# A change to a kernel

A Trainium2 kernel in Tile for eight cores. Each change is traced through the code before it is run; then its result is given, and at the end why.

## The reference

~~~python
import numpy as np
import jax
import jax.numpy as jnp
def _softmax(x, axis=-1):
    return jax.nn.softmax(x, axis=axis)
def _gelu(x):
    return jax.nn.gelu(x, approximate=True)
def _silu(x):
    return jax.nn.silu(x)
def _sigmoid(x):
    return jax.nn.sigmoid(x)
def _layernorm(x, axis=-1, eps=1e-05):
    m = jnp.mean(x, axis=axis, keepdims=True)
    v = jnp.var(x, axis=axis, keepdims=True)
    return (x - m) / jnp.sqrt(v + eps)
def _scatter_add(tgt, idx, src, axis=0):
    return tgt.at[idx].add(src)
def _segment_sum(src, seg, n):
    return jax.ops.segment_sum(src, seg, n)
kernel_name = 'mk_xattn_ffn_d1_seqx_r2_4c7ecb'
def setup_float32(seed: int=0):
    np.random.seed(seed)
    _w = jnp.asarray
    def _rec_inputs():
        import jax
        import jax.numpy as jnp
        _rk = jax.random.key(0)
        x = 7.22e-05 + 1 * jax.random.normal(jax.random.fold_in(_rk, 1), (16, 512, 512), jnp.float32)
        _lenS = 512 - jax.random.randint(jax.random.fold_in(_rk, 7), (16,), 0, max(1, 512 // 4) + 1, jnp.int32)
        _lenS2 = 77 - jax.random.randint(jax.random.fold_in(_rk, 8), (16,), 0, max(1, 77 // 4) + 1, jnp.int32)
        _ctx_1024P = jax.random.normal(jax.random.fold_in(_rk, 11), (16, 16, 512), jnp.float32)
        _ctx_1024c = jax.random.dirichlet(jax.random.fold_in(_rk, 511), 0.3 * jnp.ones((16,), jnp.float32), (16, 77))
        _ctx_1024t = jnp.einsum('bsk,bkd->bsd', _ctx_1024c, _ctx_1024P)
        _ctx_1024t = _ctx_1024t * jax.lax.rsqrt(jnp.mean(jnp.square(_ctx_1024t)) + 1e-12) * 0.953939
        ctx_1024 = -0.000514642 + 1.00011 * (_ctx_1024t + 0.3 * jax.random.normal(jax.random.fold_in(_rk, 611), (16, 77, 512), jnp.float32))
        return (x, ctx_1024)
    x, ctx_1024 = _rec_inputs()
    def _L0_xattn_setup():
        import jax, jax.numpy as jnp
        import numpy as np
        B, L_ENC, L_DEC, D = (16, 256, 128, 512)
        key = jax.random.key(0)
        k1, k2, k3, k4, k5, k6 = jax.random.split(key, 6)
        encoder_hc = jax.random.normal(k1, (B, L_ENC, D), dtype=jnp.float32)
        decoder_hq = jax.random.normal(k2, (B, L_DEC, D), dtype=jnp.float32)
        w_sim = jax.random.normal(k3, (3 * D,), dtype=jnp.float32) * 0.02
        b_sim = jax.random.normal(k4, (1,), dtype=jnp.float32) * 0.02
        W_qv = jax.random.normal(k5, (4 * D, D), dtype=jnp.float32) * 0.02
        b_qv = jax.random.normal(k6, (D,), dtype=jnp.float32) * 0.02
        return {'encoder_hc': encoder_hc, 'decoder_hq': decoder_hq, 'w_sim': w_sim, 'b_sim': b_sim, 'W_qv': W_qv, 'b_qv': b_qv}
    _L0_xattn_all = _L0_xattn_setup()
    _L0_xattn_in = {k: v for k, v in _L0_xattn_all.items() if k in ('w_sim', 'b_sim', 'W_qv', 'b_qv')}
    del _L0_xattn_all
    def _L0_ffn_setup():
        import jax, jax.numpy as jnp
        import numpy as np
        B, S, D_MODEL, D_FF = (4, 1024, 512, 2048)
        def _quantum_transform(hidden, theta, w_real, w_imag):
            imag = w_imag * jnp.sin(theta + hidden * 0.1)
            quantum_phase = jnp.cos(theta) * w_real + jnp.sin(theta) * w_imag
            return hidden + quantum_phase * imag * 0.1
        key = jax.random.key(0)
        ks = jax.random.split(key, 8)
        return {'x': jax.random.normal(ks[0], (B, S, D_MODEL), dtype=jnp.float32), 'W1': jax.random.normal(ks[1], (D_MODEL, D_FF), dtype=jnp.float32) * (1.0 / np.sqrt(D_MODEL)), 'b1': jnp.zeros((D_FF,), dtype=jnp.float32), 'quantum_phases': jax.random.normal(ks[2], (D_FF,), dtype=jnp.float32) * (2.0 * np.pi), 'quantum_weights_real': jax.random.normal(ks[3], (D_FF,), dtype=jnp.float32) * 0.1, 'quantum_weights_imag': jax.random.normal(ks[4], (D_FF,), dtype=jnp.float32) * 0.1, 'W2': jax.random.normal(ks[5], (D_FF, D_MODEL), dtype=jnp.float32) * (1.0 / np.sqrt(D_FF)), 'b2': jnp.zeros((D_MODEL,), dtype=jnp.float32)}
    _L0_ffn_all = _L0_ffn_setup()
    _L0_ffn_in = {k: v for k, v in _L0_ffn_all.items() if k in ('W1', 'b1', 'quantum_phases', 'quantum_weights_real', 'quantum_weights_imag', 'W2', 'b2')}
    del _L0_ffn_all
    return {'x': x, 'ctx_1024': ctx_1024, 'L0_xattn_w_sim': _L0_xattn_in['w_sim'], 'L0_xattn_b_sim': _L0_xattn_in['b_sim'], 'L0_xattn_W_qv': _L0_xattn_in['W_qv'], 'L0_xattn_b_qv': _L0_xattn_in['b_qv'], 'L0_ffn_W1': _L0_ffn_in['W1'], 'L0_ffn_b1': _L0_ffn_in['b1'], 'L0_ffn_quantum_phases': _L0_ffn_in['quantum_phases'], 'L0_ffn_quantum_weights_real': _L0_ffn_in['quantum_weights_real'], 'L0_ffn_quantum_weights_imag': _L0_ffn_in['quantum_weights_imag'], 'L0_ffn_W2': _L0_ffn_in['W2'], 'L0_ffn_b2': _L0_ffn_in['b2']}
def reference_float32(x, ctx_1024, L0_xattn_w_sim, L0_xattn_b_sim, L0_xattn_W_qv, L0_xattn_b_qv, L0_ffn_W1, L0_ffn_b1, L0_ffn_quantum_phases, L0_ffn_quantum_weights_real, L0_ffn_quantum_weights_imag, L0_ffn_W2, L0_ffn_b2):
    import jax
    import jax.numpy as jnp
    def _L0_xattn_ref(encoder_hc, decoder_hq, w_sim, b_sim, W_qv, b_qv):
        import jax, jax.numpy as jnp
        import numpy as np
        B, L_ENC, L_DEC, D = (16, 256, 128, 512)
        d = encoder_hc.shape[-1]
        w1, w2, w3 = (w_sim[:d], w_sim[d:2 * d], w_sim[2 * d:])
        Sim = (encoder_hc @ w1)[:, :, None] + (decoder_hq @ w2)[:, None, :] + jnp.einsum('bid,bjd->bij', encoder_hc * w3, decoder_hq) + b_sim[0]
        A = jax.nn.softmax(Sim, axis=2)
        hq_hat = jnp.einsum('bij,bjd->bid', A, decoder_hq)
        Batt = jax.nn.softmax(jnp.max(Sim, axis=2), axis=1)
        hc_bar = jnp.einsum('bi,bid->bd', Batt, encoder_hc)[:, None, :]
        hc_hat = jnp.broadcast_to(hc_bar, encoder_hc.shape)
        feats = jnp.concatenate([encoder_hc, hq_hat, encoder_hc * hq_hat, encoder_hc * hc_hat], axis=-1)
        hcq = feats @ W_qv + b_qv
        return hcq
    def _L0_ffn_ref(x, W1, b1, quantum_phases, quantum_weights_real, quantum_weights_imag, W2, b2):
        import jax, jax.numpy as jnp
        import numpy as np
        B, S, D_MODEL, D_FF = (4, 1024, 512, 2048)
        def _quantum_transform(hidden, theta, w_real, w_imag):
            imag = w_imag * jnp.sin(theta + hidden * 0.1)
            quantum_phase = jnp.cos(theta) * w_real + jnp.sin(theta) * w_imag
            return hidden + quantum_phase * imag * 0.1
        hidden = jnp.einsum('bsd,df->bsf', x, W1) + b1
        q = _quantum_transform(hidden, quantum_phases, quantum_weights_real, quantum_weights_imag)
        act = jax.nn.relu(q)
        return jnp.einsum('bsf,fd->bsd', act, W2) + b2
    x = x + _L0_xattn_ref(_layernorm(x, axis=-1), ctx_1024, L0_xattn_w_sim, L0_xattn_b_sim, L0_xattn_W_qv, L0_xattn_b_qv)
    x = x + _L0_ffn_ref(_layernorm(x, axis=-1), L0_ffn_W1, L0_ffn_b1, L0_ffn_quantum_phases, L0_ffn_quantum_weights_real, L0_ffn_quantum_weights_imag, L0_ffn_W2, L0_ffn_b2)
    return x
_drawn_inputs = setup_float32
def setup_float32(seed=0):
    import zlib
    import numpy as np
    out = dict(_drawn_inputs(seed))
    spreads = {'L0_ffn_b1': (0.0, 0.1), 'L0_ffn_b2': (0.0, 0.1)}
    factors = {'L0_xattn_b_qv': 3.124,
     'L0_ffn_quantum_phases': 8.0,
     'L0_ffn_quantum_weights_real': 41.652,
     'L0_ffn_quantum_weights_imag': 8.0}
    for name, (base, spread) in spreads.items():
        noise = np.random.default_rng([zlib.crc32(name.encode()), seed]).standard_normal(out[name].shape)
        drawn = base * np.exp(spread * noise) if base else spread * noise
        out[name] = jnp.asarray(drawn.astype(out[name].dtype))
    for name, factor in factors.items():
        out[name] = (out[name] * factor).astype(out[name].dtype)
    return out
def setup_inputs():
    return {k: jnp.asarray(v).astype(jnp.bfloat16) for k, v in setup_float32(0).items()}
def reference(**inputs):
    out = reference_float32(**{k: v.astype(jnp.float32) for k, v in inputs.items()})
    return jax.tree.map(lambda v: v.astype(jnp.bfloat16), out)
~~~

## The kernel

This version passes the check below.

~~~python
import math
import concourse.tile as tile
from concourse import bass, mybir
from concourse.libnrt import (
    PhysicalAddress,
    get_dma_mask_from_physical,
    logical_to_physical_core_id,
)
from concourse.masks import make_identity
BF = mybir.dt.bfloat16
F32 = mybir.dt.float32
I32 = mybir.dt.int32
I16 = mybir.dt.int16
ALU = mybir.AluOpType
ACTF = mybir.ActivationFunctionType
AX = mybir.AxisListType
NB = 2
S = 512
D = 512
J = 77
F = 2048
T = 4
K = 4
M = 16
EPS = 1e-5
TURN = 65536.0
UNIT = TURN / (2.0 * math.pi)
RAD = (2.0 * math.pi / TURN) * (1.0 - 3e-7)
def input_shard_spec():
    c = ("core_a", "core_b", "hbm")
    return {"x": (c, None, None), "ctx_1024": (c, None, None)}
def kernel(tc, ins, outs):
    nc = tc.nc
    x, ctx = ins["x"], ins["ctx_1024"]
    out = outs[0]
    w_sim, b_qv = ins["L0_xattn_w_sim"], ins["L0_xattn_b_qv"]
    W_qv, W1, W2 = ins["L0_xattn_W_qv"], ins["L0_ffn_W1"], ins["L0_ffn_W2"]
    b1, b2 = ins["L0_ffn_b1"], ins["L0_ffn_b2"]
    th, wr, wi = (
        ins["L0_ffn_quantum_phases"],
        ins["L0_ffn_quantum_weights_real"],
        ins["L0_ffn_quantum_weights_imag"],
    )
    from contextlib import ExitStack
    es = ExitStack()
    const = es.enter_context(tc.tile_pool(name="const", bufs=1))
    wk = es.enter_context(tc.tile_pool(name="wk", bufs=2))
    ff = es.enter_context(tc.tile_pool(name="ff", bufs=4))
    ps_h = es.enter_context(tc.tile_pool(name="ps_h", bufs=3, space=bass.MemoryType.PSUM))
    ps_a = es.enter_context(tc.tile_pool(name="ps_a", bufs=3, space=bass.MemoryType.PSUM))
    ps_t = es.enter_context(tc.tile_pool(name="ps_t", bufs=2, space=bass.MemoryType.PSUM))
    groups = [[(i, 0, D)] for i in range(7)]
    groups += [[(7, 0, D // 2)], [(7, D // 2, D)]]
    land = [
        nc.dram_tensor(f"land{g}", [8, len(p), 128, p[0][2] - p[0][1]], BF)
        for g, p in enumerate(groups)
    ]
    with es, tc.collective(
        replica_groups=[list(range(8))], shared_outs=[a[:] for a in land], sems=len(groups)
    ) as cc:
        xs = [const.tile([128, T, D], BF, name=f"xs{b}") for b in range(NB)]
        hq = [const.tile([J, D], BF, name=f"hq{b}") for b in range(NB)]
        wq = const.tile([128, 4, K, D], BF, name="wq")
        w1 = const.tile([128, K, F], BF, name="w1")
        w2 = const.tile([128, M, D], BF, name="w2")
        prm = const.tile([64, 128], BF, name="prm")
        wsr = const.tile([12, 128], BF, name="wsr")
        b2t = const.tile([128, D], BF, name="b2t")
        hqWs = [const.tile([J + 1, D], BF, name=f"hqW{b}") for b in range(NB)]
        ATs = [const.tile([J + 1, S], BF, name=f"AT{b}") for b in range(NB)]
        xv = [x[b].rearrange("(t p) d -> p t d", p=128) for b in range(NB)]
        for t in range(T):
            nc.sync.dma_start(out=xs[0][:, t, :], in_=xv[0][:, t, :])
            if t == 1:
                nc.sync.dma_start(out=hq[0][:], in_=ctx[0])
                nc.sync.dma_start(
                    out=wsr[:], in_=w_sim.rearrange("(m p) -> m p", p=128)
                )
        nc.sync.dma_start(out=xs[1][:], in_=xv[1])
        nc.sync.dma_start(out=hq[1][:], in_=ctx[1])
        wqv = W_qv.rearrange("(g k p) n -> p g k n", g=4, p=128)
        nc.sync.dma_start(out=wq[:, 1], in_=wqv[:, 1])
        for g in (2, 3, 0):
            nc.sync.dma_start(out=wq[:, g], in_=wqv[:, g])
        w1v = W1.rearrange("(k p) f -> p k f", p=128)
        for q in range(4):
            nc.sync.dma_start(
                out=w1[:, :, q * 512 : (q + 1) * 512],
                in_=w1v[:, :, q * 512 : (q + 1) * 512],
            )
        w2v = W2.rearrange("(m p) n -> p m n", p=128)
        for q in range(4):
            nc.sync.dma_start(
                out=w2[:, q * 4 : (q + 1) * 4, :], in_=w2v[:, q * 4 : (q + 1) * 4, :]
            )
        ident = const.tile([128, 128], BF, name="ident")
        make_identity(nc, ident[:])
        ones = const.tile([128, 512], BF, name="ones")
        nc.vector.memset(ones[:], 1.0)
        mhalf = const.tile([128, T], F32, name="mhalf")
        nc.vector.memset(mhalf[:], -0.5)
        def late_loads():
            for b in range(NB):
                nc.gpsimd.memset(ATs[b][:], 1.0)
                nc.gpsimd.dma_start(out=hqWs[b][J : J + 1, :], in_=b_qv[:].unsqueeze(0))
            for i, v in enumerate((th, wr, wi, b1)):
                nc.gpsimd.dma_start(
                    out=prm[16 * i : 16 * i + 16, :],
                    in_=v.rearrange("(m p) -> m p", p=128),
                )
            nc.gpsimd.dma_start(out=b2t[:], in_=b2[:].partition_broadcast(128))
        warm = ps_h.tile([128, S], F32, name="warm", tag="h")
        for i in range(6):
            nc.tensor.matmul(
                warm[:], lhsT=ones[:, 0:128], rhs=ones[:], start=True, stop=True
            )
        wcol = const.tile([128, 12], F32, name="wcol")
        w2c = const.tile([128, K], BF, name="w2c")
        def sim_params():
            pw = ps_t.tile([128, 12], BF, name="pw", tag="tp")
            nc.tensor.transpose(pw[:], wsr[:], ident[:12, :12])
            nc.scalar.copy(wcol[:], pw[:])
            nc.scalar.copy(w2c[:], pw[:, 4:8])
        prmT = const.tile([128, 64], F32, name="prmT")
        phb = const.tile([128, M], F32, name="phb")
        gg = const.tile([128, M], F32, name="gg")
        b1T = prmT[:, 48:64]
        sc = const.tile([128, 2 * M], F32, name="sc")
        phs = const.tile([128, 2 * M], I32, name="phs")
        def ffn_params():
            pp = ps_t.tile([128, 64], BF, name="pp", tag="tp")
            nc.tensor.transpose(pp[:], prm[:], ident[:64, :64])
            nc.vector.tensor_copy(prmT[:], pp[:])
            thT = prmT[:, 0:M]
            ph = phs[:].rearrange("p (a m) -> p a m", a=2)
            nc.gpsimd.tensor_scalar(
                ph[:, 0], thT, UNIT, 0.0, op0=ALU.mult, op1=ALU.add
            )
            nc.gpsimd.tensor_scalar(
                ph[:, 1], thT, UNIT, TURN / 4, op0=ALU.mult, op1=ALU.add
            )
            ph16 = phs[:].bitcast(I16)[:, 0 : 4 * M : 2]
            phf = const.tile([128, M], F32, name="phf")
            nc.gpsimd.tensor_copy(phf[:], ph16[:, 0:M])
            nc.gpsimd.tensor_scalar_mul(phb[:], b1T, 0.1 * UNIT)
            nc.gpsimd.tensor_add(phb[:], phb[:], phf[:])
        def ffn_gain():
            wrT, wiT = prmT[:, M : 2 * M], prmT[:, 2 * M : 3 * M]
            ph16 = phs[:].bitcast(I16)[:, 0 : 4 * M : 2]
            nc.scalar.activation(sc[:], ph16, ACTF.Sin, scale=RAD)
            g2 = const.tile([128, M], F32, name="g2")
            nc.gpsimd.tensor_mul(gg[:], sc[:, M : 2 * M], wrT)
            nc.gpsimd.tensor_mul(g2[:], sc[:, 0:M], wiT)
            nc.gpsimd.tensor_add(gg[:], gg[:], g2[:])
            nc.gpsimd.tensor_mul(gg[:], gg[:], wiT)
            nc.gpsimd.tensor_scalar_mul(gg[:], gg[:], 0.1)
        def rstd(mv, rs, a, b):
            ve = wk.tile([128, T], F32, name="ve")
            nc.gpsimd.tensor_scalar_add(ve[:, a:b], mv[:, a:b, 1], EPS)
            nc.gpsimd.tensor_tensor(
                rs[:, a:b], ve[:, a:b], mhalf[:, a:b], op=ALU.pow
            )
        def stats(mv, ts, src):
            sts = []
            for t in ts:
                st_ = wk.tile([128, 6], F32, name="st_")
                nc.vector.bn_stats(st_[:], src(t))
                sts.append(st_)
            for t, st_ in zip(ts, sts):
                nc.vector.bn_aggr(mv[:, t, :], st_[:])
        def evac(eng, dst, src):
            if eng is nc.scalar:
                nc.scalar.copy(dst, src)
            else:
                eng.tensor_copy(dst, src)
        def transpose_in(src, dst, t, eng, alt=False):
            pool, tag = (ps_h, "h") if alt else (ps_t, "tp")
            tp = pool.tile([128, K, 128], BF, name="tp", tag=tag)
            for k in range(K):
                nc.tensor.transpose(
                    tp[:, k, :], src[:, k * 128 : (k + 1) * 128], ident[:]
                )
            evac(eng, dst[:, :, t * 128 : (t + 1) * 128], tp[:])
        st = [dict() for _ in range(NB)]
        for b in range(NB):
            q = st[b]
            for n, shape, dt in (
                ("mv", [128, T, 2], F32),
                ("rs", [128, T], F32),
                ("xn", [128, T, D], BF),
                ("xnT", [128, K, S], BF),
                ("hqT", [128, K, J], BF),
                ("G", [128, K, J], BF),
                ("srow", [1, T, J], BF),
                ("nmx", [128, T], F32),
                ("ex", [128, T, J], BF),
                ("rsum", [128, T], F32),
                ("An", [128, T, J], BF),
                ("e", [128, T], BF),
                ("ngm", [128, 1], F32),
                ("hcs", [128, K], F32),
                ("Wp", [128, K, D], BF),
                ("z", [128, K, S], BF),
                ("x1", [128, T, D], F32),
                ("mv2", [128, T, 2], F32),
                ("rs2", [128, T], F32),
                ("xn2T", [128, K, S], BF),
            ):
                q[n] = const.tile(shape, dt, name=f"{n}{b}")
        def tok_stats(b, ts):
            stats(st[b]["mv"], ts, lambda t: xs[b][:, t, :])
        def tok_rstd(b, a, e):
            rstd(st[b]["mv"], st[b]["rs"], a, e)
        def tok_apply(b, t):
            mv, rs, xn = (st[b][n] for n in ("mv", "rs", "xn"))
            nc.vector.tensor_scalar(
                xn[:, t, :],
                xs[b][:, t, :],
                mv[:, t, 0:1],
                rs[:, t : t + 1],
                op0=ALU.subtract,
                op1=ALU.mult,
            )
        def tok_T(b, t, eng, alt=False):
            transpose_in(st[b]["xn"][:, t, :], st[b]["xnT"], t, eng, alt)
        def ctx_side(b):
            hqT, G, srow = (st[b][n] for n in ("hqT", "G", "srow"))
            hp = ps_t.tile([128, K, J + 1], BF, name="hp", tag="tp")
            for k in range(K):
                nc.tensor.transpose(
                    hp[:, k, 0:J], hq[b][:, k * 128 : (k + 1) * 128], ident[:J, :J]
                )
            nc.scalar.copy(hqT[:], hp[:, :, 0:J])
            for k in range(K):
                nc.scalar.activation(
                    G[:, k, :],
                    hp[:, k, 0:J],
                    ACTF.Identity,
                    scale=wcol[:, 8 + k : 9 + k],
                    bias=wcol[:, k : k + 1],
                )
            sp = ps_h.tile([1, J], F32, name="sp", tag="h")
            for k in range(K):
                nc.tensor.matmul(
                    sp[:],
                    lhsT=w2c[:, k : k + 1],
                    rhs=hqT[:, k, :],
                    start=(k == 0),
                    stop=(k == K - 1),
                )
            nc.scalar.copy(srow[:], sp[:].unsqueeze(1).to_broadcast([1, T, J]))
        def ctx_w2(b):
            hw = ps_h.tile([J, D], F32, name="hw", tag="h")
            for k in range(K):
                nc.tensor.matmul(
                    hw[:],
                    lhsT=st[b]["hqT"][:, k, :],
                    rhs=wq[:, 1, k, :],
                    start=(k == 0),
                    stop=(k == K - 1),
                )
            nc.scalar.copy(hqWs[b][0:J, :], hw[:])
        def simil(b):
            G, srow, xnT, nmx = (st[b][n] for n in ("G", "srow", "xnT", "nmx"))
            sim = ps_h.tile([128, T, 128], F32, name="sim", tag="h")
            nc.tensor.matmul(
                sim[:, :, 0:J], lhsT=ones[0:1, 0:128], rhs=srow[:],
                start=True, stop=False,
            )
            for t in range(T):
                for k in range(K):
                    nc.tensor.matmul(
                        sim[:, t, 0:J],
                        lhsT=xnT[:, k, t * 128 : (t + 1) * 128],
                        rhs=G[:, k, :],
                        start=False,
                        stop=(t == T - 1 and k == K - 1),
                    )
            st[b]["sim"] = sim
        def smax(b):
            sim, nmx, ex, rsum = (st[b][n] for n in ("sim", "nmx", "ex", "rsum"))
            nc.vector.tensor_reduce(
                nmx[:], sim[:, :, 0:J], axis=AX.X, op=ALU.max, negate=True
            )
            for t in range(T):
                nc.scalar.activation(
                    ex[:, t, :],
                    sim[:, t, 0:J],
                    ACTF.Exp,
                    bias=nmx[:, t : t + 1],
                    accum_out=rsum[:, t : t + 1],
                )
        def gmax(b):
            m1 = wk.tile([128, 1], BF, name="m1")
            nc.vector.tensor_reduce(m1[:], st[b]["nmx"][:], axis=AX.X, op=ALU.min)
            mp = ps_t.tile([1, 128], BF, name="mp", tag="tp")
            nc.tensor.transpose(mp[:], m1[:], ident[:])
            st[b]["mp"] = mp
        def gmax2(b):
            mg = wk.tile([1, 1], BF, name="mg")
            nc.vector.tensor_reduce(mg[:], st[b]["mp"][:], axis=AX.X, op=ALU.min)
            mb = ps_t.tile([128, 1], F32, name="mb", tag="tp")
            nc.tensor.matmul(
                mb[:], lhsT=ones[0:1, 0:128], rhs=mg[:], start=True, stop=True
            )
            nc.vector.tensor_copy(st[b]["ngm"][:], mb[:])
            nc.scalar.activation(
                st[b]["e"][:], st[b]["nmx"][:], ACTF.Exp,
                scale=-1.0, bias=st[b]["ngm"][:],
            )
        def anorm(b):
            rinv = wk.tile([128, T], F32, name="rinv")
            nc.vector.reciprocal(rinv[:], st[b]["rsum"][:])
            nc.vector.tensor_tensor(
                st[b]["An"][:],
                st[b]["ex"][:],
                rinv[:].unsqueeze(2).to_broadcast([128, T, J]),
                op=ALU.mult,
            )
        def attn_t(b):
            An = st[b]["An"]
            ap_ = ps_t.tile([J, T, 128], BF, name="ap_", tag="tp")
            for t in range(T):
                nc.tensor.transpose(ap_[:, t, :], An[:, t, :], ident[:])
            nc.vector.tensor_copy(
                ATs[b][0:J, :], ap_[:].rearrange("j t p -> j (t p)")
            )
        def pooled(b):
            xn, e = st[b]["xn"], st[b]["e"]
            hc = ps_h.tile([128, 8], F32, name="hc", tag="h")
            for k in range(K):
                for t in range(T):
                    nc.tensor.matmul(
                        hc[:, k : k + 1],
                        lhsT=xn[:, t, k * 128 : (k + 1) * 128],
                        rhs=e[:, t : t + 1],
                        start=(t == 0),
                        stop=(t == T - 1),
                    )
            for t in range(T):
                nc.tensor.matmul(
                    hc[:, 4:5],
                    lhsT=ones[:, 0:128],
                    rhs=e[:, t : t + 1],
                    start=(t == 0),
                    stop=(t == T - 1),
                )
            zi = wk.tile([128, 1], F32, name="zi")
            nc.vector.reciprocal(zi[:], hc[:, 4:5])
            nc.vector.tensor_scalar_mul(st[b]["hcs"][:], hc[:, 0:4], zi[:])
        def wprep(b, k):
            Wp, hcs = st[b]["Wp"], st[b]["hcs"]
            w4 = wk.tile([128, D], BF, name="w4", bufs=4)
            nc.scalar.activation(
                w4[:], wq[:, 3, k, :], ACTF.Identity, scale=hcs[:, k : k + 1]
            )
            st[b][f"w4{k}"] = w4
        def wadd(b, k):
            nc.vector.tensor_add(
                st[b]["Wp"][:, k, :], st[b][f"w4{k}"][:], wq[:, 0, k, :]
            )
        def qmm(b, k):
            pool, tag = (ps_h, "h") if k == 3 else (ps_a, "acc")
            qp = pool.tile([128, S], F32, name="qp", tag=tag)
            nc.tensor.matmul(
                qp[:],
                lhsT=hq[b][:, k * 128 : (k + 1) * 128],
                rhs=ATs[b][0:J, :],
                start=True,
                stop=True,
            )
            if k % 2:
                qs = wk.tile([128, S], BF, name="qs")
                nc.scalar.copy(qs[:], qp[:])
                qp = qs
            st[b][f"qp{k}"] = qp
        def zmul(b, k):
            nc.vector.tensor_mul(
                st[b]["z"][:, k, :], st[b]["xnT"][:, k, :], st[b][f"qp{k}"][:]
            )
        def mix_z(b, t):
            z = st[b]["z"]
            acc = ps_a.tile([128, D], F32, name="acc", tag="acc")
            ts = slice(t * 128, (t + 1) * 128)
            nc.tensor.matmul(
                acc[:], lhsT=ATs[b][:, ts], rhs=hqWs[b][:], start=True, stop=False
            )
            for k in (0, 1, 2, 3):
                nc.tensor.matmul(
                    acc[:], lhsT=z[:, k, ts], rhs=wq[:, 2, k, :],
                    start=False, stop=False,
                )
            st[b][f"acc{t}"] = acc
        def mix_w(b, t):
            xnT, Wp, acc = st[b]["xnT"], st[b]["Wp"], st[b][f"acc{t}"]
            ts = slice(t * 128, (t + 1) * 128)
            for k in range(K):
                nc.tensor.matmul(
                    acc[:], lhsT=xnT[:, k, ts], rhs=Wp[:, k, :],
                    start=False, stop=(k == K - 1),
                )
        def resid(b, t):
            x1 = st[b]["x1"]
            nc.vector.tensor_add(x1[:, t, :], st[b][f"acc{t}"][:], xs[b][:, t, :])
            stats(st[b]["mv2"], [t], lambda t: x1[:, t, :])
        def n2_rstd(b, a, e):
            rstd(st[b]["mv2"], st[b]["rs2"], a, e)
        def n2_apply(b, t):
            x1, mv2, rs2 = (st[b][n] for n in ("x1", "mv2", "rs2"))
            xn2 = wk.tile([128, D], BF, name="xn2", bufs=4)
            nc.vector.tensor_scalar(
                xn2[:],
                x1[:, t, :],
                mv2[:, t, 0:1],
                rs2[:, t : t + 1],
                op0=ALU.subtract,
                op1=ALU.mult,
            )
            st[b][f"xn2{t}"] = xn2
        def n2_T(b, t, eng):
            transpose_in(st[b][f"xn2{t}"][:], st[b]["xn2T"], t, eng)
        def add_b2(b):
            x1 = st[b]["x1"]
            for t in range(T):
                nc.gpsimd.tensor_add(x1[:, t, :], x1[:, t, :], b2t[:])
        acts = [const.tile([128, M, S], BF, name=f"act{b}") for b in range(NB)]
        def ffn1(b, m0, m1, c0=0, c1=S):
            xn2T = st[b]["xn2T"]
            w = c1 - c0
            n = S // w
            for m in range(m0, m1, n):
                h = ps_h.tile([128, n, w], F32, name="h", tag="h")
                yi = ff.tile([128, n, w], I32, name="yi")
                for i in range(n):
                    for k in range(K):
                        nc.tensor.matmul(
                            h[:, i, :],
                            lhsT=w1[:, k, (m + i) * 128 : (m + i + 1) * 128],
                            rhs=xn2T[:, k, c0:c1],
                            start=(k == 0),
                            stop=(k == K - 1),
                        )
                for i in range(n):
                    nc.scalar.activation(
                        yi[:, i, :],
                        h[:, i, :],
                        ACTF.Identity,
                        scale=0.1 * UNIT,
                        bias=phb[:, m + i : m + i + 1],
                    )
                sn = ff.tile([128, n, w], BF, name="sn")
                nc.scalar.activation(
                    sn[:].rearrange("p n w -> p (n w)"),
                    yi[:].rearrange("p n w -> p (n w)").bitcast(I16)[:, 0 : 2 * S : 2],
                    ACTF.Sin,
                    scale=RAD,
                )
                u = ff.tile([128, n, w], BF, name="u")
                for i in range(n):
                    nc.vector.scalar_tensor_tensor(
                        u[:, i, :],
                        sn[:, i, :],
                        gg[:, m + i : m + i + 1],
                        h[:, i, :],
                        op0=ALU.mult,
                        op1=ALU.add,
                    )
                for i in range(n):
                    nc.vector.tensor_scalar(
                        acts[b][:, m + i, c0:c1],
                        u[:, i, :],
                        b1T[:, m + i : m + i + 1],
                        0.0,
                        op0=ALU.add,
                        op1=ALU.max,
                    )
        ys = const.tile([128, 8, D], BF, name="ys")
        def ffn2(b, t, parts=1):
            x1 = st[b]["x1"]
            w = D // parts
            for c in range(0, D, w):
                acc = ps_a.tile([128, w], F32, name="acc2", tag="acc")
                for m in range(M):
                    nc.tensor.matmul(
                        acc[:],
                        lhsT=acts[b][:, m, t * 128 : (t + 1) * 128],
                        rhs=w2[:, m, c : c + w],
                        start=(m == 0),
                        stop=(m == M - 1),
                    )
                    if parts == 1 and m % 4 == 3 and m < M - 1:
                        yield
                nc.vector.tensor_add(
                    ys[:, b * T + t, c : c + w], acc[:], x1[:, t, c : c + w]
                )
            yield
        def chain(*gens):
            for g in gens:
                yield from g
        def take(g, n):
            for _ in range(n):
                next(g)
        V, A = nc.vector, nc.scalar
        E = mybir.EngineType
        with tc.manual_schedule(engines={E.PE, E.Activation, E.DVE, E.Pool}):
            tok_stats(0, [0, 1])
            tok_rstd(0, 0, 2)
            sim_params()
            ctx_side(0)
            tok_stats(0, [2, 3])
            tok_rstd(0, 2, 4)
            late_loads()
            tok_apply(0, 0)
            tok_apply(0, 1)
            tok_stats(1, [0])
            tok_T(0, 0, A)
            tok_apply(0, 2)
            tok_apply(0, 3)
            tok_T(0, 1, V, True)
            tok_T(0, 2, A)
            tok_T(0, 3, V, True)
            tok_stats(1, [1])
            simil(0)
            smax(0)
            gmax(0)
            tok_stats(1, [2])
            ctx_w2(0)
            gmax2(0)
            anorm(0)
            tok_stats(1, [3])
            tok_rstd(1, 0, 4)
            ctx_side(1)
            attn_t(0)
            pooled(0)
            for k in range(K):
                qmm(0, k)
            zmul(0, 0)
            zmul(0, 1)
            zmul(0, 2)
            zmul(0, 3)
            for t in range(T):
                tok_apply(1, t)
            wprep(0, 0)
            wprep(0, 1)
            mix_z(0, 0)
            mix_z(0, 1)
            tok_T(1, 0, A)
            tok_T(1, 1, V)
            wadd(0, 0)
            wadd(0, 1)
            wprep(0, 2)
            wprep(0, 3)
            mix_z(0, 2)
            tok_T(1, 2, A)
            wadd(0, 2)
            wadd(0, 3)
            tok_T(1, 3, V)
            mix_w(0, 0)
            simil(1)
            resid(0, 0)
            smax(1)
            mix_w(0, 1)
            gmax(1)
            resid(0, 1)
            n2_rstd(0, 0, 2)
            gmax2(1)
            mix_w(0, 2)
            ctx_w2(1)
            anorm(1)
            mix_z(0, 3)
            attn_t(1)
            resid(0, 2)
            mix_w(0, 3)
            pooled(1)
            for k in range(K):
                qmm(1, k)
            ffn_params()
            n2_apply(0, 0)
            n2_apply(0, 1)
            resid(0, 3)
            n2_rstd(0, 2, 4)
            for k in range(K):
                zmul(1, k)
            n2_T(0, 0, A)
            n2_T(0, 1, A)
            wprep(1, 0)
            wprep(1, 1)
            wprep(1, 2)
            wprep(1, 3)
            ffn_gain()
            mix_z(1, 0)
            n2_apply(0, 2)
            n2_apply(0, 3)
            mix_z(1, 1)
            for k in range(K):
                wadd(1, k)
            n2_T(0, 2, V)
            n2_T(0, 3, A)
            mix_w(1, 0)
            resid(1, 0)
            ffn1(0, 0, 2)
            mix_w(1, 1)
            resid(1, 1)
            n2_rstd(1, 0, 2)
            ffn1(0, 2, 4)
            mix_z(1, 2)
            mix_w(1, 2)
            resid(1, 2)
            ffn1(0, 4, 6)
            mix_z(1, 3)
            mix_w(1, 3)
            resid(1, 3)
            n2_rstd(1, 2, 4)
            ffn1(0, 6, 8)
            n2_apply(1, 0)
            n2_apply(1, 1)
            ffn1(0, 8, 10)
            n2_T(1, 0, V)
            n2_T(1, 1, A)
            n2_apply(1, 2)
            n2_apply(1, 3)
            ffn1(0, 10, 13)
            n2_T(1, 2, V)
            n2_T(1, 3, A)
            add_b2(0)
            add_b2(1)
            ffn1(0, 13, 16)
            f = chain(*(ffn2(0, t) for t in range(T)), ffn2(1, 0), ffn2(1, 1))
            for p in range(8):
                ffn1(1, 2 * p, 2 * p + 2, 0, 256)
                if p >= 2:
                    take(f, 2)
            take(f, 3)
            for p in range(8):
                ffn1(1, 2 * p, 2 * p + 2, 256, 512)
                if p < 7:
                    take(f, 1)
            take(f, 2)
            for _ in f:
                pass
            for _ in chain(ffn2(1, 2), ffn2(1, 3, 2)):
                pass
        ov = out.rearrange("(r b) (t p) d -> r (b t) p d", r=8, p=128)
        for arm in tc.SwitchCoreId(
            [mybir.EngineType.Pool, mybir.EngineType.SP], n=256
        ):
            rank = arm.logical % 8
            if rank == 0:
                root = arm.logical
                rp = arm.pa.phys
                inc = 0
                for r in range(1, 8):
                    ps = logical_to_physical_core_id(
                        root + r, arm.node_id_4, trn_type="TRN2"
                    )
                    inc += get_dma_mask_from_physical(ps, rp).bit_count()
                cc.wait_entry_barrier(synchronizes=[a[:] for a in land])
                for g, p in enumerate(groups):
                    i0, c0, c1 = p[0]
                    i1 = i0 + len(p)
                    nc.sync.dma_start(
                        out=ov[0, i0:i1, :, c0:c1].rearrange("i p d -> p i d"),
                        in_=ys[:, i0:i1, c0:c1],
                    )
                    cc.wait_inc(cc.sems[g], len(p) * inc, acquire=[land[g][:]])
                    nc.sync.dma_start(
                        out=ov[1:8, i0:i1, :, c0:c1], in_=land[g][1:8]
                    )
            else:
                rp = logical_to_physical_core_id(
                    arm.logical - rank, arm.node_id_4, trn_type="TRN2"
                )
                mask = get_dma_mask_from_physical(arm.pa.phys, rp)
                pa = PhysicalAddress.from_phys(rp, node_id=arm.pa.node_id)
                for g, p in enumerate(groups):
                    for j, (i, c0, c1) in enumerate(p):
                        cc.remote_dma(
                            land[g][rank, j],
                            ys[:, i, c0:c1],
                            remote_sem=cc.sems[g],
                            pid=pa.pnc,
                            routing_id=pa.rid,
                            dma_engine_mask=mask,
                        )
~~~

## The check

Each version is built for the chip and then run in the instruction-level simulator with its race detector on. The run must end, and the outputs must be finite and agree with the reference within bounds. A version can fail by a data race, a semaphore race, a deadlock, NaN or inf, wrong values, a read of memory that it has not written, or a refusal by the build. The simulator fills memory that was never written with NaN and refuses most reads of bytes that still belong to an earlier tile. Tile gives a tile its slot at its first write; tiles of one tag take their slots in the order in which the code first writes them, while other ready work may be reordered; a deadlock over slots is found when the kernel is built.

## Change 1, to the kernel above

~~~diff
--- before.py
+++ after.py
@@ -45,18 +45,20 @@
     es = ExitStack()
     const = es.enter_context(tc.tile_pool(name="const", bufs=1))
     wk = es.enter_context(tc.tile_pool(name="wk", bufs=2))
-    ff = es.enter_context(tc.tile_pool(name="ff", bufs=4))
+    ff = es.enter_context(tc.tile_pool(name="ff", bufs=3))
     ps_h = es.enter_context(tc.tile_pool(name="ps_h", bufs=3, space=bass.MemoryType.PSUM))
     ps_a = es.enter_context(tc.tile_pool(name="ps_a", bufs=3, space=bass.MemoryType.PSUM))
     ps_t = es.enter_context(tc.tile_pool(name="ps_t", bufs=2, space=bass.MemoryType.PSUM))
-    groups = [[(i, 0, D)] for i in range(7)]
-    groups += [[(7, 0, D // 2)], [(7, D // 2, D)]]
-    land = [
-        nc.dram_tensor(f"land{g}", [8, len(p), 128, p[0][2] - p[0][1]], BF)
-        for g, p in enumerate(groups)
-    ]
+    groups = [(i, 0, D) for i in range(7)]
+    groups += [(7, 0, D // 2), (7, D // 2, D)]
+    landD = [nc.dram_tensor(f"land{i}", [8, 128, D], BF) for i in range(T)]
+    landS = const.tile([128, T, 7, D], BF, name="landS")
+    def landing(i, rank, c0, c1):
+        if i < T:
+            return landD[i][rank, :, c0:c1]
+        return landS[:, i - T, rank - 1, c0:c1]
     with es, tc.collective(
-        replica_groups=[list(range(8))], shared_outs=[a[:] for a in land], sems=len(groups)
+        replica_groups=[list(range(8))], shared_outs=[a[:] for a in landD] + [landS[:]], sems=len(groups)
     ) as cc:
         xs = [const.tile([128, T, D], BF, name=f"xs{b}") for b in range(NB)]
         hq = [const.tile([J, D], BF, name=f"hq{b}") for b in range(NB)]
@@ -109,11 +111,13 @@
                     in_=v.rearrange("(m p) -> m p", p=128),
                 )
             nc.gpsimd.dma_start(out=b2t[:], in_=b2[:].partition_broadcast(128))
-        warm = ps_h.tile([128, S], F32, name="warm", tag="h")
-        for i in range(6):
-            nc.tensor.matmul(
-                warm[:], lhsT=ones[:, 0:128], rhs=ones[:], start=True, stop=True
-            )
+        def warm(n):
+            wp = ps_h.tile([128, S], F32, name="wp", tag="h")
+            for i in range(n):
+                nc.tensor.matmul(
+                    wp[:], lhsT=ones[:, 0:128], rhs=ones[:], start=True, stop=True
+                )
+        warm(6)
         wcol = const.tile([128, 12], F32, name="wcol")
         w2c = const.tile([128, K], BF, name="w2c")
         def sim_params():
@@ -187,8 +191,6 @@
             for n, shape, dt in (
                 ("mv", [128, T, 2], F32),
                 ("rs", [128, T], F32),
-                ("xn", [128, T, D], BF),
-                ("xnT", [128, K, S], BF),
                 ("hqT", [128, K, J], BF),
                 ("G", [128, K, J], BF),
                 ("srow", [1, T, J], BF),
@@ -199,14 +201,17 @@
                 ("e", [128, T], BF),
                 ("ngm", [128, 1], F32),
                 ("hcs", [128, K], F32),
-                ("Wp", [128, K, D], BF),
-                ("z", [128, K, S], BF),
                 ("x1", [128, T, D], F32),
                 ("mv2", [128, T, 2], F32),
                 ("rs2", [128, T], F32),
-                ("xn2T", [128, K, S], BF),
             ):
                 q[n] = const.tile(shape, dt, name=f"{n}{b}")
+            scr = const.tile([128, M, S], BF, name=f"scr{b}")
+            q["scr"] = scr
+            q["xn"] = scr[:, 0:4, :]
+            q["xnT"] = scr[:, 4:8, :]
+            q["Wp"] = scr[:, 8:12, :]
+            q["z"] = q["xn2T"] = scr[:, 12:16, :]
         def tok_stats(b, ts):
             stats(st[b]["mv"], ts, lambda t: xs[b][:, t, :])
         def tok_rstd(b, a, e):
@@ -423,7 +428,7 @@
             x1 = st[b]["x1"]
             for t in range(T):
                 nc.gpsimd.tensor_add(x1[:, t, :], x1[:, t, :], b2t[:])
-        acts = [const.tile([128, M, S], BF, name=f"act{b}") for b in range(NB)]
+        acts = [const.tile([128, M, S], BF, name="act0"), st[0]["scr"]]
         def ffn1(b, m0, m1, c0=0, c1=S):
             xn2T = st[b]["xn2T"]
             w = c1 - c0
@@ -507,6 +512,7 @@
             tok_rstd(0, 0, 2)
             sim_params()
             ctx_side(0)
+            warm(3)
             tok_stats(0, [2, 3])
             tok_rstd(0, 2, 4)
             late_loads()
@@ -517,83 +523,85 @@
             tok_apply(0, 2)
             tok_apply(0, 3)
             tok_T(0, 1, V, True)
+            warm(2)
             tok_T(0, 2, A)
             tok_T(0, 3, V, True)
+            warm(1)
             tok_stats(1, [1])
             simil(0)
             smax(0)
             gmax(0)
+            ctx_w2(0)
+            warm(2)
             tok_stats(1, [2])
-            ctx_w2(0)
-            gmax2(0)
             anorm(0)
-            tok_stats(1, [3])
-            tok_rstd(1, 0, 4)
             ctx_side(1)
             attn_t(0)
-            pooled(0)
+            gmax2(0)
             for k in range(K):
                 qmm(0, k)
             zmul(0, 0)
+            pooled(0)
             zmul(0, 1)
             zmul(0, 2)
             zmul(0, 3)
+            tok_stats(1, [3])
+            tok_rstd(1, 0, 4)
+            mix_z(0, 0)
+            for k in range(K):
+                wprep(0, k)
+            mix_z(0, 1)
+            wadd(0, 0)
+            wadd(0, 1)
             for t in range(T):
                 tok_apply(1, t)
-            wprep(0, 0)
-            wprep(0, 1)
-            mix_z(0, 0)
-            mix_z(0, 1)
-            tok_T(1, 0, A)
+            mix_z(0, 2)
+            tok_T(1, 0, V)
             tok_T(1, 1, V)
-            wadd(0, 0)
-            wadd(0, 1)
-            wprep(0, 2)
-            wprep(0, 3)
-            mix_z(0, 2)
-            tok_T(1, 2, A)
             wadd(0, 2)
             wadd(0, 3)
-            tok_T(1, 3, V)
             mix_w(0, 0)
+            tok_T(1, 2, A)
+            tok_T(1, 3, A)
+            resid(0, 0)
+            mix_w(0, 1)
             simil(1)
-            resid(0, 0)
             smax(1)
-            mix_w(0, 1)
+            mix_w(0, 2)
             gmax(1)
             resid(0, 1)
             n2_rstd(0, 0, 2)
+            ctx_w2(1)
+            mix_z(0, 3)
+            anorm(1)
+            mix_w(0, 3)
+            attn_t(1)
             gmax2(1)
-            mix_w(0, 2)
-            ctx_w2(1)
-            anorm(1)
-            mix_z(0, 3)
-            attn_t(1)
             resid(0, 2)
-            mix_w(0, 3)
+            for k in range(K):
+                qmm(1, k)
+            zmul(1, 0)
             pooled(1)
-            for k in range(K):
-                qmm(1, k)
-            ffn_params()
+            zmul(1, 1)
+            zmul(1, 2)
+            zmul(1, 3)
+            mix_z(1, 0)
             n2_apply(0, 0)
             n2_apply(0, 1)
             resid(0, 3)
             n2_rstd(0, 2, 4)
-            for k in range(K):
-                zmul(1, k)
-            n2_T(0, 0, A)
-            n2_T(0, 1, A)
-            wprep(1, 0)
-            wprep(1, 1)
-            wprep(1, 2)
-            wprep(1, 3)
+            ffn_params()
+            for k in range(K):
+                wprep(1, k)
+            n2_T(0, 0, V)
+            n2_T(0, 1, V)
+            mix_z(1, 1)
             ffn_gain()
-            mix_z(1, 0)
+            for k in range(K):
+                wadd(1, k)
             n2_apply(0, 2)
             n2_apply(0, 3)
-            mix_z(1, 1)
-            for k in range(K):
-                wadd(1, k)
+            mix_z(1, 2)
             n2_T(0, 2, V)
             n2_T(0, 3, A)
             mix_w(1, 0)
@@ -603,7 +611,6 @@
             resid(1, 1)
             n2_rstd(1, 0, 2)
             ffn1(0, 2, 4)
-            mix_z(1, 2)
             mix_w(1, 2)
             resid(1, 2)
             ffn1(0, 4, 6)
@@ -611,23 +618,23 @@
             mix_w(1, 3)
             resid(1, 3)
             n2_rstd(1, 2, 4)
-            ffn1(0, 6, 8)
+            ffn1(0, 6, 10)
             n2_apply(1, 0)
             n2_apply(1, 1)
-            ffn1(0, 8, 10)
+            ffn1(0, 10, 13)
             n2_T(1, 0, V)
             n2_T(1, 1, A)
-            n2_apply(1, 2)
-            n2_apply(1, 3)
-            ffn1(0, 10, 13)
-            n2_T(1, 2, V)
-            n2_T(1, 3, A)
             add_b2(0)
             add_b2(1)
             ffn1(0, 13, 16)
+            n2_apply(1, 2)
+            n2_apply(1, 3)
             f = chain(*(ffn2(0, t) for t in range(T)), ffn2(1, 0), ffn2(1, 1))
             for p in range(8):
                 ffn1(1, 2 * p, 2 * p + 2, 0, 256)
+                if p == 1:
+                    n2_T(1, 2, V)
+                    n2_T(1, 3, A)
                 if p >= 2:
                     take(f, 2)
             take(f, 3)
@@ -654,31 +661,33 @@
                         root + r, arm.node_id_4, trn_type="TRN2"
                     )
                     inc += get_dma_mask_from_physical(ps, rp).bit_count()
-                cc.wait_entry_barrier(synchronizes=[a[:] for a in land])
-                for g, p in enumerate(groups):
-                    i0, c0, c1 = p[0]
-                    i1 = i0 + len(p)
-                    nc.sync.dma_start(
-                        out=ov[0, i0:i1, :, c0:c1].rearrange("i p d -> p i d"),
-                        in_=ys[:, i0:i1, c0:c1],
-                    )
-                    cc.wait_inc(cc.sems[g], len(p) * inc, acquire=[land[g][:]])
-                    nc.sync.dma_start(
-                        out=ov[1:8, i0:i1, :, c0:c1], in_=land[g][1:8]
-                    )
+                cc.wait_entry_barrier(
+                    synchronizes=[a[:] for a in landD] + [landS[:]]
+                )
+                for g, (i, c0, c1) in enumerate(groups):
+                    nc.sync.dma_start(out=ov[0, i, :, c0:c1], in_=ys[:, i, c0:c1])
+                    if i < T:
+                        cc.wait_inc(cc.sems[g], inc, acquire=[landD[i][:]])
+                        nc.sync.dma_start(out=ov[1:8, i], in_=landD[i][1:8])
+                    else:
+                        src = landS[:, i - T, :, c0:c1]
+                        cc.wait_inc(cc.sems[g], inc, acquire=[src])
+                        nc.sync.dma_start(
+                            out=ov[1:8, i, :, c0:c1].rearrange("r p d -> p r d"),
+                            in_=src,
+                        )
             else:
                 rp = logical_to_physical_core_id(
                     arm.logical - rank, arm.node_id_4, trn_type="TRN2"
                 )
                 mask = get_dma_mask_from_physical(arm.pa.phys, rp)
                 pa = PhysicalAddress.from_phys(rp, node_id=arm.pa.node_id)
-                for g, p in enumerate(groups):
-                    for j, (i, c0, c1) in enumerate(p):
-                        cc.remote_dma(
-                            land[g][rank, j],
-                            ys[:, i, c0:c1],
-                            remote_sem=cc.sems[g],
-                            pid=pa.pnc,
-                            routing_id=pa.rid,
-                            dma_engine_mask=mask,
-                        )
+                for g, (i, c0, c1) in enumerate(groups):
+                    cc.remote_dma(
+                        landing(i, rank, c0, c1),
+                        ys[:, i, c0:c1],
+                        remote_sem=cc.sems[g],
+                        pid=pa.pnc,
+                        routing_id=pa.rid,
+                        dma_engine_mask=mask,
+                    )
~~~

### Trace

1. The diff, hunk by hunk.
- Pools: `ff` goes from 4 to 3 slots (tags yi, sn, u). `groups` becomes flat tuples. `land*` becomes four DRAM tensors `landD` (i < 4) plus the SBUF tile `landS` [128,4,7,512], and `shared_outs` follows.
- `warm` becomes a function taking tiles of tag "h" in `ps_h`.
- xn, xnT, Wp, z and xn2T become slices of one tile `scr{b}` [128,16,512]. z and xn2T share rows 12:16.
- `acts[1]` becomes `st[0]["scr"]`.
- Schedule: extra `warm` calls; gmax2 after attn_t; pooled after zmul 0; mix_z(1,2) earlier; ffn_params later; n2_apply(1,2) and n2_apply(1,3) after add_b2; n2_T(1,2) and n2_T(1,3) inside the p loop.
- Tail: root waits per group with `inc`, reads `landD` or `landS`; senders use `landing`.

2. Space, bytes per partition. Added: landS 4·7·512·2 = 28672. Removed: five 4096-byte tiles per batch (40960 for two) against two scr of 16384 (32768), so −8192; act1 −16384; one slot of yi (2048), sn (1024) and u (1024), −4096. Net 28672 − 8192 − 16384 − 4096 = 0. The total is the passing one. PSUM pools are unchanged at 3+3+2 = 8 banks.

3. Does `acts[1]` overwrite the xn2T that ffn1(1) is still reading? `acts = [const.tile(..., name="act0"), st[0]["scr"]]` gives batch 1 the scratch of batch 0. ffn1(1) reads `st[1]["xn2T"]`, rows 12:16 of scr1, a different tile. The last reader of scr0 is ffn1(0,13,16), written before the loop over p. First trip: m=0,1 write scr0[:,0:2,0:256], long after pooled(0) read xn. Last trip: m=14,15 write rows that held xn2T(0), already consumed. Tile orders these through overlapping accesses of one tile. This closes on the index 0 in `st[0]["scr"]`.

4. z shared with xn2T, batch 0: n2_T(0,0) writes all four rows, columns 0:128. The readers mix_z(0,0..2) come early, and mix_z(0,3) stands after ctx_w2(1), before any n2_T(0,·). Batch 1: mix_z(1,3) follows ffn1(0,4,6), while n2_T(1,0) follows ffn1(0,10,13). All z reads are earlier.

5. Tag "tp", two slots. gmax(0) takes mp, held until gmax2(0). ctx_side(1) takes the other for hp, and attn_t(0) needs one for ap_ before gmax2(0) frees mp. Must ap_ wait for mp? Slots come from a free pool, and hp is freed by the ACT instructions of ctx_side(1), which wait for no later DVE work. So ap_ takes the slot of hp. Then mb takes a slot after the reduce that reads mp. For batch 1 only ap_ stands between gmax(1) and gmax2(1), and the other slot is free.

6. Tag "acc", three slots. At qmm(1,·): acc0, acc1, acc2 of batch 0 are freed by resid(0,0..2), and acc3 took one and stays held until resid(0,3), which DVE reaches after zmul(1,3). qmm(1,0) and qmm(1,1) take the other two. qmm(1,2) needs a third: `if k % 2:` copies qp1 into qs on ACT, freeing that slot without any later DVE instruction. mix_z(1,0) takes a slot freed by zmul. mix_z(1,1) and mix_z(1,2) follow resid(0,3), so three accumulators are live, and resid(1,0) frees one before the next request after them. No cycle.

7. Tag "h", three slots: each wp is written only by PE and is released after its last matmul. qp3 is copied to qs by ACT. hc is read by DVE in pooled. Nothing holds three slots for later work. w4 has four slots: wprep(0,0..3) take them, and wadd(0,0..3) all precede wprep(1,0). xn2 has four slots: n2_apply(1,t) reuses slots whose n2_T(0,t) came earlier.

8. Moved producers. tok_rstd(1,0,4) follows stats 0..3 of batch 1 and precedes tok_apply(1,t). hcs(0) from pooled(0) precedes wprep(0). All wadd(0) precede mix_w(0,0). ffn_params and ffn_gain precede ffn1(0,0,2). e(0) from gmax2(0) precedes pooled(0). Each name is written before it is read.

9. n2_T(1,2) and n2_T(1,3) at p == 1: ffn1(1,0..2,0,256) and all other trips of the first loop read xn2T columns 0:256, from n2_T(1,0) and n2_T(1,1). Columns 256:512 are first read in the second loop. `f` yields 4·4+8 = 24 times; taken are 12+3+7+2 = 24. ffn2(1,0) starts after 16 yields, inside the second loop, when columns 0:256 of every m exist.

10. n2_apply(1,2) and n2_apply(1,3): which x1 do they read? The new order is `add_b2(0)`, `add_b2(1)`, `ffn1(0, 13, 16)`, `n2_apply(1, 2)`, `n2_apply(1, 3)`. add_b2(1) runs `nc.gpsimd.tensor_add(x1[:, t, :], x1[:, t, :], b2t[:])` for t = 0..3, in place. n2_apply then reads `x1[:, t, :]` as the layer-norm input, with mv2 taken by resid and rs2 by n2_rstd before the add. Before the change both applies stood ahead of add_b2. Tile keeps program order on overlapping accesses, so the DVE read waits for the Pool write: no race, and certainly the sum x1 + b2 on every core.
For t = 2, 3 of batch 1, xn2 = (x1 + b2 − mean)·rstd instead of (x1 − mean)·rstd. n2_apply(1,0) and n2_apply(1,1) precede the add and are right.

11. Is the shift zero? The drawn b2 is zeros, but the wrapper sets `'L0_ffn_b2': (0.0, 0.1)`, so b2 is 0.1 times a normal draw. x1 has a spread of somewhat over 1, so xn2 is off by about 0.07 to 0.1 per element. W1 is scaled by 1/sqrt(512), so hidden is off by about 0.08. About half passes the relu, and W2 with 1/sqrt(2048) gives an output error near 0.05 in rms, peaks near 0.2, against an output of rms about 1.5. That is about 3 to 4 percent on a quarter of the rows, well beyond bf16 rounding. The exact bound is not printed.

12. Tail. Senders with rank 1..7 write `landS[:, i - T, rank - 1, c0:c1]`, indices 0..6, i−T 0..3. Root reads [128,7,c] into `"r p d -> p r d"`, shapes equal. Groups 7 and 8 write disjoint halves, each with its own semaphore, awaited at `inc` with `acquire=[src]`. i < 4 always has full width, so `ov[1:8, i]` matches `landD[i][1:8]`. landS has its own slot in a one-slot pool, and the entry barrier names it. No crossbar transpose runs beside the remote writes, so the hang in the Trainium skill's page on debugging hangs does not apply. How the collective treats an SBUF shared output is not printed.

13. Weighing. Space, slots, aliasing and landing close on printed lines. The fault is step 10: add_b2(1) now precedes two layer-norm applies, with a nonzero b2, on every schedule. It gives finite outputs that are wrong in the last two token tiles of every second batch. The doubt left is whether the unseen bound is looser than a few percent. The forecast is wrong values.

Verdict before the run: it gives wrong values (chance of passing: 25 in 100).

### Result

The version gave wrong values.

~~~text
AssertionError: relative error 2.172738e-02 > 2e-2
assert 0.021727376821262967 < 0.02
~~~

## Trying a fix

Step 10 found the fault: `add_b2(1)` stands before `n2_apply(1, 2)` and `n2_apply(1, 3)`, which normalise x1 + b2. The reported relative error 2.172738e-02 passes the bound 2e-2, in line with step 11's few percent on a quarter of the rows. The add must follow both applies.

~~~diff
--- before.py
+++ after.py
@@ -626,8 +626,8 @@
             n2_T(1, 1, A)
             add_b2(0)
-            add_b2(1)
             ffn1(0, 13, 16)
             n2_apply(1, 2)
             n2_apply(1, 3)
+            add_b2(1)
             f = chain(*(ffn2(0, t) for t in range(T)), ffn2(1, 0), ffn2(1, 1))
             for p in range(8):
~~~

Both late applies now read x1 before b2 is added, and the first reader of the sum, `ffn2(1, 0)`, comes in the second loop, well after `add_b2(1)`. No tile, slot or byte is added, and Pool has nothing queued between that DVE waits for. What remains is a second numerical fault hidden under the small excess over 2e-2. Chance of passing: 88 in 100.

The patched version passed the check.

The run confirms that moving `add_b2(1)` behind both late applies brings the values within bounds, with no race reported; the patched version was not run on a chip. The patch cures the fault. It keeps everything that the change moved; only the place of that add differs. Moving the two applies ahead of `add_b2(1)` would also do, but no run tried it.

## Why change 1 failed

The rule comes from the reference: the layer norm sees x before `b2` is added, and `b2` joins only after the second matmul. The kernel before the change kept to it because all four `n2_apply(1, ·)` stood ahead of `add_b2(1)`. Tile's ordering gives no protection here: it faithfully orders the Pool write ahead of the DVE read, and a chip would compute the same wrong values (not run).

The trace in hindsight. The forecast was right, and steps 10 and 11 decided it. Step 11's size was a rough estimate for a quarter of the rows; if the check is a norm ratio over the whole output (its form is not printed), 4 percent there comes to about 2 percent, so the narrow miss fits. The result settles step 13's doubt about a looser bound. Step 12 left open how the collective treats an SBUF shared output; the patched version keeps `landS` and passed, so the build, the simulator and its race detector accept it there.

To carry over. When a schedule change moves an in-place add or its readers, list every read of that buffer that now stands on the other side of the write, and check against the reference whether it must see the value before or after the add. Statistics taken from the buffer earlier must also still describe the values read with them.
